# A change to a kernel

A Trainium2 kernel in Tile for eight cores. Each change is traced through the code before it is run; then its result is given, and at the end why.

## The inputs

From the reference program:

~~~python
kernel_name = 'mk_sandwich_d1_jaxref_r4_2e5e98'
~~~

The reference program's inputs, by name, type and shape, before any split over the cores:

~~~text
L0_attn_hidden: bfloat16 [8, 512, 256]
L0_attn_norm1_w: bfloat16 [256]
L0_attn_norm2_w: bfloat16 [256]
L0_attn_g_wq: bfloat16 [256, 256]
L0_attn_g_kv_down: bfloat16 [256, 64]
L0_attn_g_k_up: bfloat16 [64, 64]
L0_attn_g_v_up: bfloat16 [64, 64]
L0_attn_g_wo: bfloat16 [256, 256]
L0_attn_l_wq: bfloat16 [256, 256]
L0_attn_l_wk: bfloat16 [256, 64]
L0_attn_l_wv: bfloat16 [256, 64]
L0_attn_l_wo: bfloat16 [256, 256]
L0_ffn_gate_w: bfloat16 [256, 8]
L0_ffn_w1: bfloat16 [8, 256, 1024]
L0_ffn_w2: bfloat16 [8, 1024, 256]
L0_ffn_w3: bfloat16 [8, 256, 1024]
~~~

## The kernel

This version passes the check below.

~~~python
from contextlib import ExitStack
import numpy as np
import ml_dtypes
from concourse import mybir
import concourse.bass as bass
F = mybir.dt.float32
R = mybir.dt.float32r
B = mybir.dt.bfloat16
ALU = mybir.AluOpType
ACT = mybir.ActivationFunctionType
AX = mybir.AxisListType
CORES = ("core_a", "core_b", "hbm")
def input_shard_spec():
    return {"L0_attn_hidden": (CORES, None, None)}
def _consts():
    pos = np.arange(512, dtype=np.float64)
    f = np.zeros((128, 2176), np.float32)
    r = np.arange(128)
    f[:, 2048:2176] = (r[:, None] // 32 == r[None] // 32) & (r[:, None] % 16 == r[None] % 16)
    f[:, 0:128] = np.eye(128)
    for p in range(128):
        f[p, 128 + 128 + p // 32] = 1.0 / 32.0
    for t in range(5):
        for g in range(4):
            f[4 * t + g, 384 + 128 * t + 32 * g : 384 + 128 * t + 32 * g + 32] = 1.0
    for li, base in enumerate((1e6, 1e4)):
        inv = (1.0 / np.float32(base) ** (np.arange(0, 16, 2, dtype=np.float32) / np.float32(16))).astype(np.float32)
        fr = np.arange(512, dtype=np.float32)[None, :] * inv[:, None]
        c, s = np.cos(fr.astype(np.float64)), np.sin(fr.astype(np.float64))
        tab = np.zeros((32, 512))
        for d in range(16):
            tab[d] = c[d // 2]
            tab[16 + d] = -s[d // 2] if d % 2 == 0 else s[d // 2]
        f[:, 1024 + 512 * li : 1536 + 512 * li] = np.tile(tab, (4, 1))
    k = np.arange(128)[:, None]
    q = np.arange(192)[None, :]
    m = np.zeros((128, 864), np.float32)
    m[:, 320:448] = q[:, :128] > k
    m[:, 448:576] = 1.0
    m[:, 576:704] = np.eye(128)
    m[:, 704:864] = np.arange(160)[None]
    m[:, 0:128] = (q[:, :128] >= k)
    m[:, 128:320] = (q >= k) & (q - k < 64)
    return f, m.astype(ml_dtypes.bfloat16)
def kernel(tc, ins, outs):
    nc = tc.nc
    cf, cm = _consts()
    cf_d = nc.inline_tensor(cf, name="cst_f")
    cm_d = nc.inline_tensor(cm, name="cst_m")
    I = {k[3:]: v for k, v in ins.items()}
    with ExitStack() as es:
        P = es.enter_context(tc.sbuf_pool(name="sb", bufs=1))
        ph = ExitStack()
        Q = ph.enter_context(tc.sbuf_pool(name="at", bufs=1))
        Q2 = ph.enter_context(tc.sbuf_pool(name="at2", bufs=2))
        PS = ph.enter_context(tc.psum_pool(name="ps", bufs=1))
        big = lambda: PS.tile([128, 2, 512], F, name="big", tag="big", bufs=2)
        acc = lambda: PS.tile([128, 512], F, name="acc", tag="acc", bufs=4)
        x = P.tile([128, 4, 256], B, name="x")
        nc.sync.dma_start(out=x[:], in_=I["attn_hidden"][0].rearrange("(t p) d -> p t d", p=128))
        cs = Q.tile([128, 2176], F, name="cs")
        nc.scalar.dma_start(out=cs[:, 0:1024], in_=cf_d[:, 0:1024])
        nw = Q.tile([128, 2, 2], B, name="nw")
        nc.sync.dma_start(out=nw[:, 0, :], in_=I["attn_norm1_w"][:].rearrange("(k p) -> p k", p=128))
        wq_b = Q.tile([128, 2, 2, 256], B, name="wq_b")
        nc.sync.dma_start(out=wq_b[:, 0], in_=I["attn_g_wq"][:, :].rearrange("(k p) n -> p k n", p=128))
        kvd_b = Q.tile([128, 2, 64], B, name="kvd_b")
        nc.sync.dma_start(out=kvd_b[:], in_=I["attn_g_kv_down"][:, :].rearrange("(k p) n -> p k n", p=128))
        up_b = Q.tile([64, 2, 64], B, name="up_b")
        nc.sync.dma_start(out=up_b[:, 0, :], in_=I["attn_g_k_up"][:, :])
        nc.sync.dma_start(out=up_b[:, 1, :], in_=I["attn_g_v_up"][:, :])
        nc.scalar.dma_start(out=cs[:, 1024:2176], in_=cf_d[:, 1024:2176])
        mk = P.tile([128, 864], B, name="mk")
        nc.scalar.dma_start(out=mk[:], in_=cm_d[:, :])
        wo_b = Q.tile([128, 2, 2, 256], B, name="wo_b")
        for li, nm in enumerate(("attn_g_wo", "attn_l_wo")):
            for g in range(4):
                nc.sync.dma_start(out=wo_b[32 * g : 32 * g + 32, li], in_=I[nm][64 * g : 64 * g + 64, :].rearrange("(pr r) n -> r pr n", r=32))
        nc.sync.dma_start(out=nw[:, 1, :], in_=I["attn_norm2_w"][:].rearrange("(k p) -> p k", p=128))
        nc.sync.dma_start(out=wq_b[:, 1], in_=I["attn_l_wq"][:, :].rearrange("(k p) n -> p k n", p=128))
        lkv_b = Q.tile([128, 2, 2, 64], B, name="lkv_b")
        nc.sync.dma_start(out=lkv_b[:, 0], in_=I["attn_l_wk"][:, :].rearrange("(k p) n -> p k n", p=128))
        nc.sync.dma_start(out=lkv_b[:, 1], in_=I["attn_l_wv"][:, :].rearrange("(k p) n -> p k n", p=128))
        w1 = P.tile([128, 8, 2, 1024], B, name="w1")
        w3 = P.tile([128, 8, 2, 1024], B, name="w3")
        w2 = P.tile([128, 8, 8, 256], B, name="w2")
        gw_b = P.tile([128, 2, 8], B, name="gw_b")
        nc.sync.dma_start(out=gw_b[:], in_=I["ffn_gate_w"][:, :].rearrange("(k p) e -> p k e", p=128))
        for e in range(8):
            nc.sync.dma_start(out=w1[:, e], in_=I["ffn_w1"][e].rearrange("(k p) f -> p k f", p=128))
            nc.sync.dma_start(out=w3[:, e], in_=I["ffn_w3"][e].rearrange("(k p) f -> p k f", p=128))
            nc.sync.dma_start(out=w2[:, e], in_=I["ffn_w2"][e].rearrange("(k p) d -> p k d", p=128))
        ident = cs[:, 0:128]
        bias = P.tile([128, 4], F, name="bias")
        nc.vector.memset(bias[:, 0:1], 1e-5)
        nc.vector.memset(bias[:, 1:2], 1e-6)
        nc.vector.memset(bias[:, 2:3], -4.0)
        nwf = Q.tile([128, 2, 2], F, name="nwf")
        wqc = Q.tile([128, 2, 2, 4, 128], R, name="wqc")
        kvd = Q.tile([128, 2, 128], R, name="kvd")
        kupc = Q.tile([64, 128], R, name="kupc")
        vup = Q.tile([64, 64], R, name="vup")
        wkc = Q.tile([128, 2, 128], R, name="wkc")
        wv = Q.tile([128, 2, 64], R, name="wv")
        wo = Q.tile([128, 2, 2, 256], R, name="wo")
        zsum = Q.tile([128, 256], R, name="zsum")
        sel = Q.tile([32, 5, 128], R, name="sel")
        G = nc.gpsimd
        zz = Q.tile([128, 2, 64], F, name="zz")
        G.memset(zz[:], 0.0)
        def rotcols(dst, src):
            G.tensor_copy(dst[:, :, 0:16], src)
            d = dst[:, :, 16:32].rearrange("p n (i two) -> p n i two", two=2)
            s = src.rearrange("p n (i two) -> p n i two", two=2)
            for w in range(2):
                G.tensor_copy(d[:, :, :, w], s[:, :, :, 1 - w])
        def wq_build(li):
            for kt in range(2):
                for t in range(4):
                    src = wq_b[:, li, kt].rearrange("p (g t d) -> p t g d", g=4, t=4)[:, t]
                    rotcols(wqc[:, li, kt, t].rearrange("p (g c) -> p g c", g=4), src)
        G.tensor_copy(kvd[:, :, 0:64], kvd_b[:])
        G.tensor_copy(kvd[:, :, 64:128], zz[:])
        wq_build(0)
        rotcols(kupc[:].rearrange("p (g c) -> p g c", g=4), up_b[:, 0].rearrange("p (g c) -> p g c", g=4))
        G.tensor_copy(vup[:], up_b[:, 1])
        G.tensor_copy(nwf[:, 0], nw[:, 0])
        G.tensor_copy(zsum[:], cs[:, 128:384])
        G.tensor_copy(sel[:], cs[0:32, 384:1024].rearrange("p (t c) -> p t c", t=5))
        psm = Q.tile([128, 128], R, name="psm")
        G.tensor_copy(psm[:], cs[:, 2048:2176])
        vp = Q.tile([128, 2, 4, 4, 48], B, name="vp")
        G.memset(vp[:], 0.0)
        onp = Q.tile([128, 48], B, name="onp")
        G.memset(onp[:], 0.0)
        G.memset(onp[:, 16:32], 1.0)
        G.tensor_copy(wo[:, 0], wo_b[:, 0])
        V = nc.vector
        S = nc.scalar
        def rsq(out, in_, beps, tmp):
            S.activation(out=tmp, in_=in_, func=ACT.Ln, bias=beps)
            S.activation(out=out, in_=tmp, func=ACT.Exp, scale=-0.5)
        def ln_stats(src, nm):
            mv = Q.tile([128, 4, 2], F, name=nm + "_mv")
            for t in range(4):
                st = Q2.tile([128, V.BN_STATS_DIM], F, name="bnst")
                V.bn_stats(out=st[:], in_=src[:, t, :])
                V.bn_aggr(out=mv[:, t, :], in_=st[:])
            return mv
        tmp4 = P.tile([128, 4], F, name="tmp4")
        mv = ln_stats(x, "ln0")
        rstd = Q.tile([128, 4], F, name="rstd0")
        rsq(rstd[:], mv[:, :, 1], bias[:, 0:1], tmp4[:])
        ms = Q.tile([128, 4], F, name="ms0")
        V.tensor_mul(ms[:], rstd[:], rstd[:])
        V.tensor_mul(ms[:], ms[:], mv[:, :, 1])
        r1 = Q.tile([128, 4], F, name="r1")
        rsq(r1[:], ms[:], bias[:, 1:2], tmp4[:])
        s1 = Q.tile([128, 4], F, name="s1")
        V.tensor_mul(s1[:], r1[:], rstd[:])
        h = P.tile([128, 4, 256], F, name="h")
        xn = P.tile([128, 4, 256], F, name="xn")
        for t in range(4):
            V.tensor_scalar(xn[:, t], x[:, t], mv[:, t, 0:1], s1[:, t : t + 1], ALU.subtract, ALU.mult)
        for t in range(4):
            V.tensor_scalar(h[:, t], x[:, t], mv[:, t, 0:1], rstd[:, t : t + 1], ALU.subtract, ALU.mult)
        def layer(li, xn, h):
            xt = Q.tile([128, 2, 512], R, name="xt", tag="xt")
            for kt in range(2):
                ps = acc()
                for t in range(4):
                    nc.tensor.transpose(ps[:, 128 * t : 128 * t + 128], xn[:, t, 128 * kt : 128 * kt + 128], ident)
                if kt == 0:
                    S.activation(out=xt[:, kt], in_=ps[:], func=ACT.Copy, scale=nwf[:, li, kt : kt + 1])
                else:
                    V.tensor_scalar(xt[:, kt], ps[:], nwf[:, li, kt : kt + 1], None, ALU.mult)
            tab = cs[:, 1024 + 512 * li : 1536 + 512 * li]
            if li == 0:
                psl = acc()
                for kt in range(2):
                    nc.tensor.matmul(psl[:], kvd[:, kt], xt[:, kt], start=kt == 0, stop=kt == 1)
                latT = Q.tile([64, 512], R, name="latT")
                S.activation(out=latT[:], in_=psl[0:64], func=ACT.Copy)
            qb = []
            for pr in range(2):
                b = big()
                for tt in range(2):
                    for kt in range(2):
                        nc.tensor.matmul(b[:, tt], wqc[:, li, kt, 2 * pr + tt], xt[:, kt], start=kt == 0, stop=kt == 1)
                qb.append(b)
            kb = acc()
            if li == 0:
                nc.tensor.matmul(kb[:], kupc[:], latT[:], start=True, stop=True)
            else:
                for kt in range(2):
                    nc.tensor.matmul(kb[:], wkc[:, kt], xt[:, kt], start=kt == 0, stop=kt == 1)
            ss = acc()
            qcr = Q.tile([128, 5, 512], R, name="qc", tag="qc")
            qc = qcr[:].bitcast(F)
            sk = Q2.tile([128, 512], R, name="sq", tag="sq", bufs=3)
            S.activation(out=sk[:], in_=kb[:], func=ACT.Square)
            nc.tensor.matmul(ss[:], zsum[:, 112:240], sk[:], start=True, stop=False)
            kc = Q2.tile([128, 512], R, name="kc", bufs=1)
            V.tensor_mul(kc[:], kb[:], tab)
            kr = acc()
            nc.tensor.matmul(kr[:], psm[:], kc[:], start=True, stop=True)
            V.tensor_copy(qcr[:, 4], kr[:])
            for pr in range(2):
                for tt in range(2):
                    sq = Q2.tile([128, 512], R, name="sq", tag="sq", bufs=3)
                    S.activation(out=sq[:], in_=qb[pr][:, tt], func=ACT.Square)
                    nc.tensor.matmul(ss[:], zsum[:, 128 - 4 * (2 * pr + tt) : 256 - 4 * (2 * pr + tt)], sq[:], start=False, stop=pr == 1 and tt == 1)
                V.tensor_mul(qcr[:, 2 * pr : 2 * pr + 2], qb[pr][:], tab.unsqueeze(1).to_broadcast([128, 2, 512]))
            order = [4, 0, 1, 2, 3]
            rt = Q.tile([32, 512], F, name="rt", tag="rt")
            rs = Q.tile([32, 512], R, name="rs", tag="rs")
            S.activation(out=rt[:], in_=ss[0:32], func=ACT.Ln, bias=bias[0:32, 1:2])
            S.activation(out=rs[:], in_=rt[:], func=ACT.Exp, scale=-0.5)
            psv = acc()
            for t in range(4):
                if li == 0:
                    nc.tensor.matmul(psv[:, 64 * t : 64 * t + 64], latT[:, 128 * t : 128 * t + 128], vup[:], start=True, stop=True)
                else:
                    for kt in range(2):
                        nc.tensor.matmul(psv[:, 64 * t : 64 * t + 64], xt[:, kt, 128 * t : 128 * t + 128], wv[:, kt], start=kt == 0, stop=kt == 1)
            S.activation(out=vp[:, li, :, :, 16:32], in_=psv[:, 0:256].rearrange("p (t g d) -> p t g d", t=4, g=4), func=ACT.Copy)
            for t in order:
                bc = acc()
                nc.tensor.matmul(bc[:], sel[0:20, t], rs[0:20], start=True, stop=True)
                V.tensor_mul(qcr[:, t], qc[:, t], bc[:])
            at = Q.tile([128, 2, 512], R, name="at", tag="at")
            for pr in range(2):
                num, den = acc(), acc()
                for tt in range(2):
                    t = 2 * pr + tt
                    wid = (512, 384, 256, 128) if li == 0 else (192, 192, 192, 128)
                    pt = [Q2.tile([128, 4, wid[j]], B, name="pt%d" % j) for j in range(4)]
                    for j in range(4):
                        q0 = 128 * j
                        q1 = 512 if li == 0 else min(512, q0 + 192)
                        for gp in range(2):
                            sc = big()
                            for gg in range(2):
                                g = 2 * gp + gg
                                r = slice(32 * g, 32 * g + 32)
                                nc.tensor.matmul(sc[:, gg, q0:q1], qcr[r, 4, q0 : q0 + 128], qcr[r, t, q0:q1], start=True, stop=True)
                            gs = slice(2 * gp, 2 * gp + 2)
                            S.activation(out=pt[j][:, gs], in_=sc[:, :, q0:q1], func=ACT.Exp, bias=bias[:, 2:3], scale=0.25)
                        if li == 0:
                            m, q2 = mk[:, 0:128], q0 + 128
                        else:
                            m, q2 = mk[:, 128 : 128 + q1 - q0], q1
                        V.tensor_mul(pt[j][:, :, 0 : q2 - q0], pt[j][:, :, 0 : q2 - q0], m.unsqueeze(1).to_broadcast([128, 4, q2 - q0]))
                    for dst, w in ((num, None), (den, onp)):
                        for j in range(4):
                            q0 = 128 * j
                            q1 = 512 if li == 0 else min(512, q0 + 192)
                            for g in range(4):
                                lo = 16 if tt == 0 else 0
                                lhs = (vp[:, li, j, g, lo : lo + 32] if w is None else w[:, lo : lo + 32])
                                first = tt == 0 and j == 0
                                if li == 0 or not first:
                                    nc.tensor.matmul(dst[32 * g : 32 * g + 32, q0:q1], lhs, pt[j][:, g], start=first, stop=tt == 1 and j == 3, skip_group_check=True)
                                else:
                                    nc.tensor.matmul(dst[32 * g : 32 * g + 32, q0:q1], lhs, pt[j][:, g], start=True, stop=False, skip_group_check=True)
                rec = Q2.tile([128, 512], F, name="rec", bufs=1)
                V.reciprocal(rec[:], den[:])
                V.tensor_mul(at[:, pr], num[:], rec[:])
            for half in range(2):
                po = acc()
                for t2 in range(2):
                    t = 2 * half + t2
                    for pr in range(2):
                        nc.tensor.matmul(po[:, 256 * t2 : 256 * t2 + 256], at[:, pr, 128 * t : 128 * t + 128], wo[:, li, pr], start=pr == 0, stop=pr == 1)
                V.tensor_add(h[:, 2 * half : 2 * half + 2], h[:, 2 * half : 2 * half + 2], po[:].rearrange("p (t d) -> p t d", t=2))
        layer(0, xn, h)
        wq_build(1)
        for kt in range(2):
            rotcols(wkc[:, kt].rearrange("p (g c) -> p g c", g=4), lkv_b[:, 0, kt].rearrange("p (g c) -> p g c", g=4))
        G.tensor_copy(wv[:], lkv_b[:, 1])
        G.tensor_copy(nwf[:, 1], nw[:, 1])
        G.tensor_copy(wo[:, 1], wo_b[:, 1])
        ss1 = Q.tile([128, 4], F, name="ss1")
        sqj = Q.tile([128, 256], F, name="sqj")
        for t in range(4):
            S.activation(out=sqj[:], in_=h[:, t], func=ACT.Square, accum_out=ss1[:, t : t + 1])
        V.tensor_scalar(ss1[:], ss1[:], 1.0 / 256.0, None, ALU.mult)
        r2 = Q.tile([128, 4], F, name="r2")
        rsq(r2[:], ss1[:], bias[:, 1:2], tmp4[:])
        for t in range(4):
            V.tensor_scalar(xn[:, t], h[:, t], r2[:, t : t + 1], None, ALU.mult)
        layer(1, xn, h)
        def ln_apply(out, src, mv, rs_):
            for t in range(4):
                V.tensor_scalar(out[:, t], src[:, t], mv[:, t, 0:1], rs_[:, t : t + 1], ALU.subtract, ALU.mult)
        mv1 = ln_stats(h, "ln1")
        rs1 = Q.tile([128, 4], F, name="rs1")
        rsq(rs1[:], mv1[:, :, 1], bias[:, 0:1], tmp4[:])
        ln_apply(h, h, mv1, rs1)
        V.tensor_add(h[:], h[:], x[:])
        mv2 = ln_stats(h, "ln2")
        rs2 = Q.tile([128, 4], F, name="rs2")
        rsq(rs2[:], mv2[:, :, 1], bias[:, 0:1], tmp4[:])
        ln_apply(xn, h, mv2, rs2)
        xsb = P.tile([128, 4, 256], B, name="xsb")
        S.activation(out=xsb[:], in_=xn[:], func=ACT.Copy)
        gw = P.tile([128, 2, 8], F, name="gw")
        G.tensor_copy(gw[:], gw_b[:])
        xsT = Q.tile([128, 2, 512], F, name="xsT", tag="xt")
        for kt in range(2):
            ps = acc()
            for t in range(4):
                nc.tensor.transpose(ps[:, 128 * t : 128 * t + 128], xn[:, t, 128 * kt : 128 * kt + 128], ident)
            if kt == 0:
                S.activation(out=xsT[:, kt], in_=ps[:], func=ACT.Copy)
            else:
                V.tensor_copy(xsT[:, kt], ps[:])
        pl = acc()
        for t in range(4):
            for kt in range(2):
                nc.tensor.matmul(pl[:, 8 * t : 8 * t + 8], xsT[:, kt, 128 * t : 128 * t + 128], gw[:, kt], start=kt == 0, stop=kt == 1)
        lg = P.tile([128, 4, 8], F, name="lg")
        V.tensor_copy(lg[:], pl[:, 0:32].rearrange("p (t e) -> p t e", t=4))
        mx = P.tile([128, 4, 8], F, name="mx")
        mi = P.tile([128, 4, 8], mybir.dt.uint32, name="mi")
        for t in range(4):
            V.max(out=mx[:, t], in_=lg[:, t])
            V.max_index(out=mi[:, t], in_max=mx[:, t], in_values=lg[:, t])
        mif = P.tile([128, 4, 2], F, name="mif")
        V.tensor_copy(mif[:], mi[:, :, 0:2])
        iota8 = mk[:, 704:712].unsqueeze(1).to_broadcast([128, 4, 8])
        oh1 = P.tile([128, 4, 8], F, name="oh1")
        oh2 = P.tile([128, 4, 8], F, name="oh2")
        V.tensor_tensor(oh1[:], iota8, mif[:, :, 0:1].to_broadcast([128, 4, 8]), ALU.is_equal)
        V.tensor_tensor(oh2[:], iota8, mif[:, :, 1:2].to_broadcast([128, 4, 8]), ALU.is_equal)
        selb = P.tile([128, 4, 8], B, name="selb")
        V.tensor_add(selb[:], oh1[:], oh2[:])
        pp = acc()
        for t in range(4):
            for u in range(t + 1):
                nc.tensor.matmul(pp[:, 8 * t : 8 * t + 8], mk[:, 320:448] if u == t else mk[:, 448:576], selb[:, u], start=u == 0, stop=u == t)
        dl = P.tile([128, 4, 1], F, name="dl")
        V.tensor_sub(dl[:], mx[:, :, 1:2], mx[:, :, 0:1])
        S.activation(out=dl[:], in_=dl[:], func=ACT.Exp)
        g1 = P.tile([128, 4, 1], F, name="g1")
        V.tensor_scalar(g1[:], dl[:], 1.0, None, ALU.add)
        V.reciprocal(g1[:], g1[:])
        V.tensor_mul(dl[:], dl[:], g1[:])
        gm = P.tile([128, 4, 8], F, name="gm")
        gmb = P.tile([128, 4, 8], B, name="gmb")
        V.tensor_mul(oh1[:], oh1[:], g1[:].to_broadcast([128, 4, 8]))
        V.tensor_mul(oh2[:], oh2[:], dl[:].to_broadcast([128, 4, 8]))
        V.tensor_add(gmb[:], oh1[:], oh2[:])
        posm = P.tile([128, 4, 8], F, name="posm")
        V.scalar_tensor_tensor(posm[:], pp[:, 0:32].rearrange("p (t e) -> p t e", t=4), 1.0, selb[:], ALU.add, ALU.mult)
        V.tensor_scalar(posm[:], posm[:], -1.0, None, ALU.add)
        ph.close()
        W2 = es.enter_context(tc.sbuf_pool(name="wk", bufs=2, reuse_waits="tile"))
        PA = es.enter_context(tc.psum_pool(name="pa", bufs=1))
        oacc = [PA.tile([128, 2, 256], F, name="oacc%d" % i) for i in range(2)]
        CAP = 160
        ib = mk[:, 576:704]
        hts, ohs = [], []
        yB = None
        def combine(c, first, last):
            ct, yb = c
            for t in range(4):
                nc.tensor.matmul(oacc[t // 2][:, t % 2], ct[:, 128 * t : 128 * t + 128], yb[:], start=first and t % 2 == 0, stop=last, skip_group_check=True)
        for e in range(8):
            oh = W2.tile([128, 4, CAP], B, name="oh", tag="oh", bufs=8)
            for t in range(4):
                V.tensor_scalar(oh[:, t], mk[:, 704:864], posm[:, t, e : e + 1], None, ALU.is_equal)
            ohs.append(oh)
            xg = PA.tile([128, 2, CAP], F, name="xg", tag="m", bufs=2)
            for kt in range(2):
                for t in range(4):
                    nc.tensor.matmul(xg[:, kt], xsb[:, t, 128 * kt : 128 * kt + 128], oh[:, t], start=t == 0, stop=t == 3)
            xgb = W2.tile([128, 2, CAP], B, name="xgb")
            S.activation(out=xgb[:], in_=xg[:], func=ACT.Copy)
            hT = W2.tile([128, 8, CAP], B, name="hT", tag="hT", bufs=8)
            hts.append(hT)
            for f0 in (0, 3, 6):
                nf = min(3, 8 - f0)
                pa = PA.tile([128, 3, CAP], F, name="pa", tag="pa", bufs=2)
                pb = PA.tile([128, 3, CAP], F, name="pb", tag="pb", bufs=2)
                for dst, w in ((pa, w1), (pb, w3)):
                    for f in range(nf):
                        for kt in range(2):
                            c0 = 128 * (f0 + f)
                            nc.tensor.matmul(dst[:, f], w[:, e, kt, c0 : c0 + 128], xgb[:, kt], start=kt == 0, stop=kt == 1)
                sa = W2.tile([128, 3, CAP], B, name="sa")
                S.activation(out=sa[:, 0:nf], in_=pa[:, 0:nf], func=ACT.Silu)
                V.tensor_mul(hT[:, f0 : f0 + nf], sa[:, 0:nf], pb[:, 0:nf])
            ctp = PA.tile([128, 512], B, name="ctp", tag="m", bufs=2)
            for t in range(4):
                nc.tensor.transpose(ctp[:, 128 * t : 128 * t + 128], oh[:, t, 0:128], ib)
            ct = W2.tile([128, 512], B, name="ct")
            V.tensor_copy(ct[:], ctp[:])
            yp = PA.tile([128, 257], F, name="yp", tag="m", bufs=2)
            for t in range(4):
                nc.tensor.matmul(yp[:, 256:257], oh[:, t, 0:128], gmb[:, t, e : e + 1], start=t == 0, stop=t == 3)
            for f in range(8):
                nc.tensor.matmul(yp[:, 0:256], hT[:, f, 0:128], w2[:, e, f], start=f == 0, stop=f == 7, skip_group_check=True)
            gs = W2.tile([128, 1], F, name="gs")
            V.tensor_copy(gs[:], yp[:, 256:257])
            yb = W2.tile([128, 256], B, name="yb")
            S.activation(out=yb[:], in_=yp[:, 0:256], func=ACT.Copy, scale=gs[:])
            combine((ct, yb), e == 0, False)
            if e % 4 == 3:
                es4 = range(e - 3, e + 1)
                ctp = PA.tile([128, 512], B, name="ctp", tag="m", bufs=2)
                for t in range(4):
                    for k4, ee in enumerate(es4):
                        nc.tensor.transpose(ctp[32 * k4 : 32 * k4 + 32, 128 * t : 128 * t + 128], ohs[ee][:, t, 128:160], ib)
                ct = W2.tile([128, 512], B, name="ct")
                V.tensor_copy(ct[:], ctp[:])
                yp = PA.tile([128, 257], F, name="yp", tag="m", bufs=2)
                for t in range(4):
                    for k4, ee in enumerate(es4):
                        nc.tensor.matmul(yp[32 * k4 : 32 * k4 + 32, 256:257], ohs[ee][:, t, 128:160], gmb[:, t, ee : ee + 1], start=t == 0, stop=t == 3, skip_group_check=True)
                for f in range(8):
                    for k4, ee in enumerate(es4):
                        nc.tensor.matmul(yp[32 * k4 : 32 * k4 + 32, 0:256], hts[ee][:, f, 128:160], w2[:, ee, f], start=f == 0, stop=f == 7, skip_group_check=True)
                gs = W2.tile([128, 1], F, name="gs")
                V.tensor_copy(gs[:], yp[:, 256:257])
                yb = W2.tile([128, 256], B, name="yb")
                S.activation(out=yb[:], in_=yp[:, 0:256], func=ACT.Copy, scale=gs[:])
                combine((ct, yb), False, e == 7)
        mv3 = P.tile([128, 4, 2], F, name="mv3")
        for t in range(4):
            st = W2.tile([128, V.BN_STATS_DIM], F, name="bnst")
            V.bn_stats(out=st[:], in_=oacc[t // 2][:, t % 2])
            V.bn_aggr(out=mv3[:, t, :], in_=st[:])
        rs3 = P.tile([128, 4], F, name="rs3")
        rsq(rs3[:], mv3[:, :, 1], bias[:, 0:1], tmp4[:])
        yo = P.tile([128, 4, 256], B, name="yo")
        for t in range(4):
            V.tensor_scalar(xn[:, t], oacc[t // 2][:, t % 2], mv3[:, t, 0:1], rs3[:, t : t + 1], ALU.subtract, ALU.mult)
        V.tensor_add(yo[:], xn[:], h[:])
        every = W2.tile([128, 8, 1024], B, name="every", bufs=1)
        with tc.collective(replica_groups=[list(range(8))], shared_outs=[every[:]], sems=1) as cc:
            (recv,) = cc.sems
            cc.remote_dma_broadcast_einops(every[:], yo[:].rearrange("p t d -> p (t d)"), remote_sem=recv, repeat="R p f -> S p R f")
            cc.wait_inc(recv, 16, acquire=[every[:]])
        nc.sync.dma_start(out=outs[0][:, :, :].rearrange("b (t p) d -> p b t d", p=128), in_=every[:].rearrange("p b (t d) -> p b t d", t=4))
~~~

## The check

Each version is built for the chip and then run in the instruction-level simulator with its race detector on. The run must end, and the outputs must be finite and agree with the reference within bounds. A version can fail by a data race, a semaphore race, a deadlock, NaN or inf, wrong values, a read of memory that it has not written, or a refusal by the build. The simulator fills memory that was never written with NaN and refuses most reads of bytes that still belong to an earlier tile. Tile gives a tile its slot at its first write; tiles of one tag take their slots in the order in which the code first writes them, while other ready work may be reordered; a deadlock over slots is found when the kernel is built. The race detector takes semaphore waits and drains, with what follows from them, as order. Queue order serves between TensorE's matmuls and transposes, except in the row-tile case below; on another engine it does not order a compute instruction's write after an earlier compute instruction's read, whatever the distance. It also counts as data races, when nothing orders them, two engines on one PSUM bank and 32-partition quadrant, reads included; two matmuls from different row tiles of one tiling mode into one bank and quadrant; and two Pool instructions in which different Q7 cores both read or both write the same 16 partitions, the cores being counted from each operand's start partition. A wait on an engine's compute instruction covers its earlier compute instructions. Most reads of SBUF or PSUM bytes last written under another tensor's name are refused, padding included.

## Change 1, to the kernel above

~~~diff
--- before.py
+++ after.py
@@ -13,16 +13,16 @@
 def input_shard_spec():
     return {"L0_attn_hidden": (CORES, None, None)}
 def _consts():
-    pos = np.arange(512, dtype=np.float64)
-    f = np.zeros((128, 2176), np.float32)
     r = np.arange(128)
-    f[:, 2048:2176] = (r[:, None] // 32 == r[None] // 32) & (r[:, None] % 16 == r[None] % 16)
+    f = np.zeros((128, 512), np.float32)
     f[:, 0:128] = np.eye(128)
-    for p in range(128):
-        f[p, 128 + 128 + p // 32] = 1.0 / 32.0
+    f[r, 128 + 128 + r // 32] = 1.0 / 32.0
+    f[:, 384:512] = (r[:, None] // 32 == r[None] // 32) & (r[:, None] % 16 == r[None] % 16)
+    sel = np.zeros((32, 640), np.float32)
     for t in range(5):
         for g in range(4):
-            f[4 * t + g, 384 + 128 * t + 32 * g : 384 + 128 * t + 32 * g + 32] = 1.0
+            sel[4 * t + g, 128 * t + 32 * g : 128 * t + 32 * g + 32] = 1.0
+    tabs = np.zeros((128, 1024), np.float32)
     for li, base in enumerate((1e6, 1e4)):
         inv = (1.0 / np.float32(base) ** (np.arange(0, 16, 2, dtype=np.float32) / np.float32(16))).astype(np.float32)
         fr = np.arange(512, dtype=np.float32)[None, :] * inv[:, None]
@@ -31,7 +31,7 @@
         for d in range(16):
             tab[d] = c[d // 2]
             tab[16 + d] = -s[d // 2] if d % 2 == 0 else s[d // 2]
-        f[:, 1024 + 512 * li : 1536 + 512 * li] = np.tile(tab, (4, 1))
+        tabs[:, 512 * li : 512 * li + 512] = np.tile(tab, (4, 1))
     k = np.arange(128)[:, None]
     q = np.arange(192)[None, :]
     m = np.zeros((128, 864), np.float32)
@@ -41,13 +41,16 @@
     m[:, 704:864] = np.arange(160)[None]
     m[:, 0:128] = (q[:, :128] >= k)
     m[:, 128:320] = (q >= k) & (q - k < 64)
-    return f, m.astype(ml_dtypes.bfloat16)
+    return f, sel, tabs, m.astype(ml_dtypes.bfloat16)
 def kernel(tc, ins, outs):
     nc = tc.nc
-    cf, cm = _consts()
+    cf, cs_, ctb, cm = _consts()
     cf_d = nc.inline_tensor(cf, name="cst_f")
+    csel_d = nc.inline_tensor(cs_, name="cst_s")
+    ctab_d = nc.inline_tensor(ctb, name="cst_t")
     cm_d = nc.inline_tensor(cm, name="cst_m")
     I = {k[3:]: v for k, v in ins.items()}
+    G, V, S, T = nc.gpsimd, nc.vector, nc.scalar, nc.tensor
     with ExitStack() as es:
         P = es.enter_context(tc.sbuf_pool(name="sb", bufs=1))
         ph = ExitStack()
@@ -56,22 +59,29 @@
         PS = ph.enter_context(tc.psum_pool(name="ps", bufs=1))
         big = lambda: PS.tile([128, 2, 512], F, name="big", tag="big", bufs=2)
         acc = lambda: PS.tile([128, 512], F, name="acc", tag="acc", bufs=4)
+        S.preload_act_table_set("natural_log_exp_and_others")
         x = P.tile([128, 4, 256], B, name="x")
-        nc.sync.dma_start(out=x[:], in_=I["attn_hidden"][0].rearrange("(t p) d -> p t d", p=128))
-        cs = Q.tile([128, 2176], F, name="cs")
-        nc.scalar.dma_start(out=cs[:, 0:1024], in_=cf_d[:, 0:1024])
+        xv = I["attn_hidden"][0].rearrange("(t p) d -> p t d", p=128)
+        nc.sync.dma_start(out=x[:, 0:2], in_=xv[:, 0:2])
+        S.dma_start(out=x[:, 2:4], in_=xv[:, 2:4])
+        wq_b = Q.tile([128, 2, 2, 256], B, name="wq_b")
+        nc.sync.dma_start(out=wq_b[:, 0], in_=I["attn_g_wq"][:, :].rearrange("(k p) n -> p k n", p=128))
+        cs = Q.tile([128, 512], R, name="cs")
+        G.dma_start(out=cs[:], in_=cf_d[:, :])
+        kvd_b = Q.tile([128, 2, 64], B, name="kvd_b")
+        nc.sync.dma_start(out=kvd_b[:], in_=I["attn_g_kv_down"][:, :].rearrange("(k p) n -> p k n", p=128))
         nw = Q.tile([128, 2, 2], B, name="nw")
         nc.sync.dma_start(out=nw[:, 0, :], in_=I["attn_norm1_w"][:].rearrange("(k p) -> p k", p=128))
-        wq_b = Q.tile([128, 2, 2, 256], B, name="wq_b")
-        nc.sync.dma_start(out=wq_b[:, 0], in_=I["attn_g_wq"][:, :].rearrange("(k p) n -> p k n", p=128))
-        kvd_b = Q.tile([128, 2, 64], B, name="kvd_b")
-        nc.sync.dma_start(out=kvd_b[:], in_=I["attn_g_kv_down"][:, :].rearrange("(k p) n -> p k n", p=128))
         up_b = Q.tile([64, 2, 64], B, name="up_b")
         nc.sync.dma_start(out=up_b[:, 0, :], in_=I["attn_g_k_up"][:, :])
         nc.sync.dma_start(out=up_b[:, 1, :], in_=I["attn_g_v_up"][:, :])
-        nc.scalar.dma_start(out=cs[:, 1024:2176], in_=cf_d[:, 1024:2176])
+        tabs = Q.tile([128, 2, 512], F, name="tabs")
+        S.dma_start(out=tabs[:, 0], in_=ctab_d[:, 0:512])
+        sel = Q.tile([32, 5, 128], R, name="sel")
+        G.dma_start(out=sel[:], in_=csel_d[:, :].rearrange("p (t c) -> p t c", t=5))
         mk = P.tile([128, 864], B, name="mk")
-        nc.scalar.dma_start(out=mk[:], in_=cm_d[:, :])
+        S.dma_start(out=mk[:], in_=cm_d[:, :])
+        S.dma_start(out=tabs[:, 1], in_=ctab_d[:, 512:1024])
         wo_b = Q.tile([128, 2, 2, 256], B, name="wo_b")
         for li, nm in enumerate(("attn_g_wo", "attn_l_wo")):
             for g in range(4):
@@ -90,55 +100,52 @@
             nc.sync.dma_start(out=w1[:, e], in_=I["ffn_w1"][e].rearrange("(k p) f -> p k f", p=128))
             nc.sync.dma_start(out=w3[:, e], in_=I["ffn_w3"][e].rearrange("(k p) f -> p k f", p=128))
             nc.sync.dma_start(out=w2[:, e], in_=I["ffn_w2"][e].rearrange("(k p) d -> p k d", p=128))
-        ident = cs[:, 0:128]
+        ident = cs[:, 0:128].bitcast(F)
+        zsum = cs[:, 128:384]
+        psm = cs[:, 384:512]
         bias = P.tile([128, 4], F, name="bias")
-        nc.vector.memset(bias[:, 0:1], 1e-5)
-        nc.vector.memset(bias[:, 1:2], 1e-6)
-        nc.vector.memset(bias[:, 2:3], -4.0)
+        V.memset(bias[:, 0:1], 1e-5)
+        V.memset(bias[:, 1:2], 1e-6)
+        V.memset(bias[:, 2:3], -4.0)
+        V.memset(bias[:, 3:4], 1e-11)
         nwf = Q.tile([128, 2, 2], F, name="nwf")
-        wqc = Q.tile([128, 2, 2, 4, 128], R, name="wqc")
+        wqc = Q.tile([128, 2, 4, 2, 128], R, name="wqc")
         kvd = Q.tile([128, 2, 128], R, name="kvd")
         kupc = Q.tile([64, 128], R, name="kupc")
         vup = Q.tile([64, 64], R, name="vup")
         wkc = Q.tile([128, 2, 128], R, name="wkc")
         wv = Q.tile([128, 2, 64], R, name="wv")
         wo = Q.tile([128, 2, 2, 256], R, name="wo")
-        zsum = Q.tile([128, 256], R, name="zsum")
-        sel = Q.tile([32, 5, 128], R, name="sel")
-        G = nc.gpsimd
         zz = Q.tile([128, 2, 64], F, name="zz")
+        vp = Q.tile([128, 2, 4, 4, 48], B, name="vp")
+        onp = Q.tile([128, 48], B, name="onp")
         G.memset(zz[:], 0.0)
-        def rotcols(dst, src):
-            G.tensor_copy(dst[:, :, 0:16], src)
-            d = dst[:, :, 16:32].rearrange("p n (i two) -> p n i two", two=2)
-            s = src.rearrange("p n (i two) -> p n i two", two=2)
-            for w in range(2):
-                G.tensor_copy(d[:, :, :, w], s[:, :, :, 1 - w])
-        def wq_build(li):
-            for kt in range(2):
-                for t in range(4):
-                    src = wq_b[:, li, kt].rearrange("p (g t d) -> p t g d", g=4, t=4)[:, t]
-                    rotcols(wqc[:, li, kt, t].rearrange("p (g c) -> p g c", g=4), src)
-        G.tensor_copy(kvd[:, :, 0:64], kvd_b[:])
-        G.tensor_copy(kvd[:, :, 64:128], zz[:])
-        wq_build(0)
-        rotcols(kupc[:].rearrange("p (g c) -> p g c", g=4), up_b[:, 0].rearrange("p (g c) -> p g c", g=4))
-        G.tensor_copy(vup[:], up_b[:, 1])
-        G.tensor_copy(nwf[:, 0], nw[:, 0])
-        G.tensor_copy(zsum[:], cs[:, 128:384])
-        G.tensor_copy(sel[:], cs[0:32, 384:1024].rearrange("p (t c) -> p t c", t=5))
-        psm = Q.tile([128, 128], R, name="psm")
-        G.tensor_copy(psm[:], cs[:, 2048:2176])
-        vp = Q.tile([128, 2, 4, 4, 48], B, name="vp")
         G.memset(vp[:], 0.0)
-        onp = Q.tile([128, 48], B, name="onp")
         G.memset(onp[:], 0.0)
         G.memset(onp[:, 16:32], 1.0)
+        G.tensor_copy(kvd[:, :, 64:128], zz[:])
+        def rotcols(dst, src):
+            d = dst.rearrange("p a n (h c) -> p a n h c", h=2)
+            G.tensor_copy(d[:, :, :, 0], src)
+            dr = d[:, :, :, 1].rearrange("p a n (i two) -> p a n i two", two=2)
+            sr = src.rearrange("p a n (i two) -> p a n i two", two=2)
+            for w in range(2):
+                G.tensor_copy(dr[:, :, :, :, w], sr[:, :, :, :, 1 - w])
+        def wq_build(li):
+            rotcols(
+                wqc[:, li].rearrange("p t k (g c) -> p t (k g) c", g=4),
+                wq_b[:, li].rearrange("p k (g t d) -> p t (k g) d", g=4, t=4),
+            )
+        def v4(ap):
+            return ap.rearrange("p (a g c) -> p a g c", a=1, g=4)
+        wq_build(0)
+        G.tensor_copy(kvd[:, :, 0:64], kvd_b[:])
+        G.tensor_copy(nwf[:, 0], nw[:, 0])
+        rotcols(v4(kupc[:]), v4(up_b[:, 0]))
+        G.tensor_copy(vup[:], up_b[:, 1])
         G.tensor_copy(wo[:, 0], wo_b[:, 0])
-        V = nc.vector
-        S = nc.scalar
-        def rsq(out, in_, beps, tmp):
-            S.activation(out=tmp, in_=in_, func=ACT.Ln, bias=beps)
+        def rsq(out, in_, beps, tmp, scale=1.0):
+            S.activation(out=tmp, in_=in_, func=ACT.Ln, bias=beps, scale=scale)
             S.activation(out=out, in_=tmp, func=ACT.Exp, scale=-0.5)
         def ln_stats(src, nm):
             mv = Q.tile([128, 4, 2], F, name=nm + "_mv")
@@ -148,135 +155,146 @@
                 V.bn_aggr(out=mv[:, t, :], in_=st[:])
             return mv
         tmp4 = P.tile([128, 4], F, name="tmp4")
+        tmp4b = P.tile([128, 4], F, name="tmp4b")
         mv = ln_stats(x, "ln0")
+        s1 = Q.tile([128, 4], F, name="s1")
+        rsq(s1[:], mv[:, :, 1], bias[:, 3:4], tmp4b[:], 1.0 + 1e-6)
         rstd = Q.tile([128, 4], F, name="rstd0")
         rsq(rstd[:], mv[:, :, 1], bias[:, 0:1], tmp4[:])
-        ms = Q.tile([128, 4], F, name="ms0")
-        V.tensor_mul(ms[:], rstd[:], rstd[:])
-        V.tensor_mul(ms[:], ms[:], mv[:, :, 1])
-        r1 = Q.tile([128, 4], F, name="r1")
-        rsq(r1[:], ms[:], bias[:, 1:2], tmp4[:])
-        s1 = Q.tile([128, 4], F, name="s1")
-        V.tensor_mul(s1[:], r1[:], rstd[:])
         h = P.tile([128, 4, 256], F, name="h")
         xn = P.tile([128, 4, 256], F, name="xn")
         for t in range(4):
             V.tensor_scalar(xn[:, t], x[:, t], mv[:, t, 0:1], s1[:, t : t + 1], ALU.subtract, ALU.mult)
         for t in range(4):
-            V.tensor_scalar(h[:, t], x[:, t], mv[:, t, 0:1], rstd[:, t : t + 1], ALU.subtract, ALU.mult)
+            G.tensor_scalar(h[:, t], x[:, t], mv[:, t, 0:1], rstd[:, t : t + 1], ALU.subtract, ALU.mult)
         def layer(li, xn, h):
             xt = Q.tile([128, 2, 512], R, name="xt", tag="xt")
             for kt in range(2):
                 ps = acc()
                 for t in range(4):
-                    nc.tensor.transpose(ps[:, 128 * t : 128 * t + 128], xn[:, t, 128 * kt : 128 * kt + 128], ident)
+                    T.transpose(ps[:, 128 * t : 128 * t + 128], xn[:, t, 128 * kt : 128 * kt + 128], ident)
                 if kt == 0:
                     S.activation(out=xt[:, kt], in_=ps[:], func=ACT.Copy, scale=nwf[:, li, kt : kt + 1])
                 else:
                     V.tensor_scalar(xt[:, kt], ps[:], nwf[:, li, kt : kt + 1], None, ALU.mult)
-            tab = cs[:, 1024 + 512 * li : 1536 + 512 * li]
+            tab = tabs[:, li]
             if li == 0:
                 psl = acc()
                 for kt in range(2):
-                    nc.tensor.matmul(psl[:], kvd[:, kt], xt[:, kt], start=kt == 0, stop=kt == 1)
+                    T.matmul(psl[:], kvd[:, kt], xt[:, kt], start=kt == 0, stop=kt == 1)
                 latT = Q.tile([64, 512], R, name="latT")
                 S.activation(out=latT[:], in_=psl[0:64], func=ACT.Copy)
             qb = []
+            kb = acc()
+            if li == 1:
+                for kt in range(2):
+                    T.matmul(kb[:], wkc[:, kt], xt[:, kt], start=kt == 0, stop=kt == 1)
             for pr in range(2):
                 b = big()
                 for tt in range(2):
                     for kt in range(2):
-                        nc.tensor.matmul(b[:, tt], wqc[:, li, kt, 2 * pr + tt], xt[:, kt], start=kt == 0, stop=kt == 1)
+                        T.matmul(b[:, tt], wqc[:, li, 2 * pr + tt, kt], xt[:, kt], start=kt == 0, stop=kt == 1)
                 qb.append(b)
-            kb = acc()
-            if li == 0:
-                nc.tensor.matmul(kb[:], kupc[:], latT[:], start=True, stop=True)
-            else:
-                for kt in range(2):
-                    nc.tensor.matmul(kb[:], wkc[:, kt], xt[:, kt], start=kt == 0, stop=kt == 1)
+                if li == 0 and pr == 0:
+                    T.matmul(kb[:], kupc[:], latT[:], start=True, stop=True)
             ss = acc()
             qcr = Q.tile([128, 5, 512], R, name="qc", tag="qc")
             qc = qcr[:].bitcast(F)
-            sk = Q2.tile([128, 512], R, name="sq", tag="sq", bufs=3)
-            S.activation(out=sk[:], in_=kb[:], func=ACT.Square)
-            nc.tensor.matmul(ss[:], zsum[:, 112:240], sk[:], start=True, stop=False)
             kc = Q2.tile([128, 512], R, name="kc", bufs=1)
             V.tensor_mul(kc[:], kb[:], tab)
             kr = acc()
-            nc.tensor.matmul(kr[:], psm[:], kc[:], start=True, stop=True)
-            V.tensor_copy(qcr[:, 4], kr[:])
+            T.matmul(kr[:], psm, kc[:], start=True, stop=True)
+            srcs = [(4, kb[:])] + [(2 * pr + tt, qb[pr][:, tt]) for pr in range(2) for tt in range(2)]
+            for i, (t, src) in enumerate(srcs):
+                sq = Q2.tile([128, 512], R, name="sq", tag="sq", bufs=3)
+                S.activation(out=sq[:], in_=src, func=ACT.Square)
+                off = 128 - 4 * t
+                T.matmul(ss[:], zsum[:, off : off + 128], sq[:], start=i == 0, stop=i == 4)
             for pr in range(2):
-                for tt in range(2):
-                    sq = Q2.tile([128, 512], R, name="sq", tag="sq", bufs=3)
-                    S.activation(out=sq[:], in_=qb[pr][:, tt], func=ACT.Square)
-                    nc.tensor.matmul(ss[:], zsum[:, 128 - 4 * (2 * pr + tt) : 256 - 4 * (2 * pr + tt)], sq[:], start=False, stop=pr == 1 and tt == 1)
                 V.tensor_mul(qcr[:, 2 * pr : 2 * pr + 2], qb[pr][:], tab.unsqueeze(1).to_broadcast([128, 2, 512]))
-            order = [4, 0, 1, 2, 3]
+                if pr == 0:
+                    V.tensor_copy(qcr[:, 4], kr[:])
             rt = Q.tile([32, 512], F, name="rt", tag="rt")
             rs = Q.tile([32, 512], R, name="rs", tag="rs")
             S.activation(out=rt[:], in_=ss[0:32], func=ACT.Ln, bias=bias[0:32, 1:2])
             S.activation(out=rs[:], in_=rt[:], func=ACT.Exp, scale=-0.5)
+            def norm(t):
+                bc = acc()
+                T.matmul(bc[:], sel[0:20, t], rs[0:20], start=True, stop=True)
+                V.tensor_mul(qcr[:, t], qc[:, t], bc[:])
+            norm(4)
+            norm(0)
             psv = acc()
             for t in range(4):
                 if li == 0:
-                    nc.tensor.matmul(psv[:, 64 * t : 64 * t + 64], latT[:, 128 * t : 128 * t + 128], vup[:], start=True, stop=True)
+                    T.matmul(psv[:, 64 * t : 64 * t + 64], latT[:, 128 * t : 128 * t + 128], vup[:], start=True, stop=True)
                 else:
                     for kt in range(2):
-                        nc.tensor.matmul(psv[:, 64 * t : 64 * t + 64], xt[:, kt, 128 * t : 128 * t + 128], wv[:, kt], start=kt == 0, stop=kt == 1)
-            S.activation(out=vp[:, li, :, :, 16:32], in_=psv[:, 0:256].rearrange("p (t g d) -> p t g d", t=4, g=4), func=ACT.Copy)
-            for t in order:
-                bc = acc()
-                nc.tensor.matmul(bc[:], sel[0:20, t], rs[0:20], start=True, stop=True)
-                V.tensor_mul(qcr[:, t], qc[:, t], bc[:])
+                        T.matmul(psv[:, 64 * t : 64 * t + 64], xt[:, kt, 128 * t : 128 * t + 128], wv[:, kt], start=kt == 0, stop=kt == 1)
+            V.tensor_copy(vp[:, li, :, :, 16:32], psv[:, 0:256].rearrange("p (t g d) -> p t g d", t=4, g=4))
             at = Q.tile([128, 2, 512], R, name="at", tag="at")
-            for pr in range(2):
-                num, den = acc(), acc()
-                for tt in range(2):
-                    t = 2 * pr + tt
-                    wid = (512, 384, 256, 128) if li == 0 else (192, 192, 192, 128)
-                    pt = [Q2.tile([128, 4, wid[j]], B, name="pt%d" % j) for j in range(4)]
-                    for j in range(4):
-                        q0 = 128 * j
-                        q1 = 512 if li == 0 else min(512, q0 + 192)
-                        for gp in range(2):
-                            sc = big()
-                            for gg in range(2):
-                                g = 2 * gp + gg
-                                r = slice(32 * g, 32 * g + 32)
-                                nc.tensor.matmul(sc[:, gg, q0:q1], qcr[r, 4, q0 : q0 + 128], qcr[r, t, q0:q1], start=True, stop=True)
-                            gs = slice(2 * gp, 2 * gp + 2)
-                            S.activation(out=pt[j][:, gs], in_=sc[:, :, q0:q1], func=ACT.Exp, bias=bias[:, 2:3], scale=0.25)
-                        if li == 0:
-                            m, q2 = mk[:, 0:128], q0 + 128
-                        else:
-                            m, q2 = mk[:, 128 : 128 + q1 - q0], q1
-                        V.tensor_mul(pt[j][:, :, 0 : q2 - q0], pt[j][:, :, 0 : q2 - q0], m.unsqueeze(1).to_broadcast([128, 4, q2 - q0]))
-                    for dst, w in ((num, None), (den, onp)):
-                        for j in range(4):
-                            q0 = 128 * j
-                            q1 = 512 if li == 0 else min(512, q0 + 192)
-                            for g in range(4):
-                                lo = 16 if tt == 0 else 0
-                                lhs = (vp[:, li, j, g, lo : lo + 32] if w is None else w[:, lo : lo + 32])
-                                first = tt == 0 and j == 0
-                                if li == 0 or not first:
-                                    nc.tensor.matmul(dst[32 * g : 32 * g + 32, q0:q1], lhs, pt[j][:, g], start=first, stop=tt == 1 and j == 3, skip_group_check=True)
-                                else:
-                                    nc.tensor.matmul(dst[32 * g : 32 * g + 32, q0:q1], lhs, pt[j][:, g], start=True, stop=False, skip_group_check=True)
-                rec = Q2.tile([128, 512], F, name="rec", bufs=1)
-                V.reciprocal(rec[:], den[:])
-                V.tensor_mul(at[:, pr], num[:], rec[:])
+            wid = (512, 384, 256, 128) if li == 0 else (192, 192, 192, 128)
+            nd = {}
+            def score(t, j):
+                q0, w = 128 * j, wid[j]
+                pt = Q2.tile([128, 4, w], B, name="pt%d" % j)
+                per = 1 if w > 256 else 2
+                for blk in range(2 // per):
+                    sc = big()
+                    for u in range(per):
+                        for b in range(2):
+                            g = 2 * b + u if per == 2 else 2 * blk + b
+                            r = slice(32 * g, 32 * g + 32)
+                            T.matmul(sc[:, b, u * w : u * w + w], qcr[r, 4, q0 : q0 + 128], qcr[r, t, q0 : q0 + w], start=True, stop=True)
+                    if per == 2:
+                        S.activation(out=pt[:].rearrange("p (b u) w -> p b (u w)", b=2), in_=sc[:, :, 0 : 2 * w], func=ACT.Exp, bias=bias[:, 2:3], scale=0.25)
+                    else:
+                        S.activation(out=pt[:, 2 * blk : 2 * blk + 2], in_=sc[:, :, 0:w], func=ACT.Exp, bias=bias[:, 2:3], scale=0.25)
+                if li == 0:
+                    m, mw = mk[:, 0:128], 128
+                else:
+                    m, mw = mk[:, 128 : 128 + w], w
+                V.tensor_mul(pt[:, :, 0:mw], pt[:, :, 0:mw], m.unsqueeze(1).to_broadcast([128, 4, mw]))
+                return pt
+            def pv(t, j, pt):
+                pr, tt = t // 2, t % 2
+                q0, w = 128 * j, wid[j]
+                if (tt, j) == (0, 0):
+                    nd[pr] = (acc(), acc())
+                lo = 16 if tt == 0 else 0
+                for i in range(2):
+                    for g in range(4):
+                        lhs = vp[:, li, j, g, lo : lo + 32] if i == 0 else onp[:, lo : lo + 32]
+                        T.matmul(nd[pr][i][32 * g : 32 * g + 32, q0 : q0 + w], lhs, pt[:, g], start=(tt, j) == (0, 0), stop=(tt, j) == (1, 3), skip_group_check=True)
+                if (tt, j) == (1, 3):
+                    num, den = nd[pr]
+                    ld = Q2.tile([128, 512], F, name="ld", bufs=1)
+                    rec = Q2.tile([128, 512], F, name="rec", bufs=1)
+                    S.activation(out=ld[:], in_=den[:], func=ACT.Ln)
+                    S.activation(out=rec[:], in_=ld[:], func=ACT.Exp, scale=-1.0)
+                    V.tensor_mul(at[:, pr], num[:], rec[:])
+            LAG = 2
+            pend = []
+            for t in range(4):
+                for j in range(4):
+                    pend.append((t, j, score(t, j)))
+                    if j == 1 and t < 3:
+                        norm(t + 1)
+                    if len(pend) > LAG:
+                        pv(*pend.pop(0))
+            for a in pend:
+                pv(*a)
             for half in range(2):
                 po = acc()
                 for t2 in range(2):
                     t = 2 * half + t2
                     for pr in range(2):
-                        nc.tensor.matmul(po[:, 256 * t2 : 256 * t2 + 256], at[:, pr, 128 * t : 128 * t + 128], wo[:, li, pr], start=pr == 0, stop=pr == 1)
+                        T.matmul(po[:, 256 * t2 : 256 * t2 + 256], at[:, pr, 128 * t : 128 * t + 128], wo[:, li, pr], start=pr == 0, stop=pr == 1)
                 V.tensor_add(h[:, 2 * half : 2 * half + 2], h[:, 2 * half : 2 * half + 2], po[:].rearrange("p (t d) -> p t d", t=2))
         layer(0, xn, h)
         wq_build(1)
         for kt in range(2):
-            rotcols(wkc[:, kt].rearrange("p (g c) -> p g c", g=4), lkv_b[:, 0, kt].rearrange("p (g c) -> p g c", g=4))
+            rotcols(v4(wkc[:, kt]), v4(lkv_b[:, 0, kt]))
         G.tensor_copy(wv[:], lkv_b[:, 1])
         G.tensor_copy(nwf[:, 1], nw[:, 1])
         G.tensor_copy(wo[:, 1], wo_b[:, 1])
@@ -284,9 +302,8 @@
         sqj = Q.tile([128, 256], F, name="sqj")
         for t in range(4):
             S.activation(out=sqj[:], in_=h[:, t], func=ACT.Square, accum_out=ss1[:, t : t + 1])
-        V.tensor_scalar(ss1[:], ss1[:], 1.0 / 256.0, None, ALU.mult)
         r2 = Q.tile([128, 4], F, name="r2")
-        rsq(r2[:], ss1[:], bias[:, 1:2], tmp4[:])
+        rsq(r2[:], ss1[:], bias[:, 1:2], tmp4[:], 1.0 / 256.0)
         for t in range(4):
             V.tensor_scalar(xn[:, t], h[:, t], r2[:, t : t + 1], None, ALU.mult)
         layer(1, xn, h)
@@ -366,6 +383,7 @@
             ct, yb = c
             for t in range(4):
                 nc.tensor.matmul(oacc[t // 2][:, t % 2], ct[:, 128 * t : 128 * t + 128], yb[:], start=first and t % 2 == 0, stop=last, skip_group_check=True)
+        S.preload_act_table_set("silu_and_others")
         for e in range(8):
             oh = W2.tile([128, 4, CAP], B, name="oh", tag="oh", bufs=8)
             for t in range(4):
@@ -431,6 +449,7 @@
             st = W2.tile([128, V.BN_STATS_DIM], F, name="bnst")
             V.bn_stats(out=st[:], in_=oacc[t // 2][:, t % 2])
             V.bn_aggr(out=mv3[:, t, :], in_=st[:])
+        S.preload_act_table_set("natural_log_exp_and_others")
         rs3 = P.tile([128, 4], F, name="rs3")
         rsq(rs3[:], mv3[:, :, 1], bias[:, 0:1], tmp4[:])
         yo = P.tile([128, 4, 256], B, name="yo")
~~~

### Trace

1. Hunks in order.
 - `_consts`: one table becomes three, `f` [128,512], `sel` [32,640], `tabs` [128,1024].
 - Loads: `x` in two DMAs, `cs` and `sel` as float32r from `G`, `tabs` from `S`; `zsum` and `psm` become views of `cs`.
 - Weights: `wqc` is relaid [li, t, kt], and `rotcols` gains a dimension.
 - Statistics: `s1` from one Ln/Exp with `bias[:, 3:4]`; `h` moves to `G`.
 - `layer`: `kb` moves, squares loop over `srcs`, `norm(t)` is spread out, `psv` is evacuated by `V`.
 - Scores: `score(t, j)` packs groups into `big` banks (two per bank when `w <= 256`); `pv` runs with a lag of 2; the reciprocal becomes Ln and Exp.
 - `ss1` scaling is folded into `rsq`; table preloads are added.

2. Constants. `zsum` is `cs[:, 128:384]`, and `f[r, 128 + 128 + r // 32]` places 1/32 at columns 256 to 259, which is zsum column 128 + p//32, as before. `off = 128 - 4 * t` gives 112 for t=4, matching the old `112:240`, and 128 for t=0. `psm` sits at 384:512, where the block pattern is written. The values agree.

3. Is a float32 source into a float32r tile legal by DMA? The Trainium skill's page on DMA says a float32r destination always casts and that casts belong to the GpSimd queue. `G.dma_start(out=cs[:], ...)` and `G.dma_start(out=sel[:], ...)` are both on that queue. `tabs` is F to F from `S`, with no cast. `ident` is a bitcast of the same bytes, and 0 and 1 survive rounding.

4. `rotcols` indices. The target `wqc[:, li]` as `p t (k g) c`: k steps 128, g steps 32, so (k g) merges since 4*32 = 128. The source has k step 256 and g step 64, so it merges too. The rotated copy is partitions plus t=4, n=8, i=8: three free dimensions. The matmul reads `wqc[:, li, 2 * pr + tt, kt]`, the same t and kt. `v4` supplies a=1 for `kupc` and `wkc`. Consistent.

5. `s1`. The old value is rstd / sqrt(var*rstd² + 1e-6) with rstd² = 1/(var + 1e-5). Multiplying out gives 1/sqrt(var + 1e-6*var + 1e-11). The new Ln uses scale 1 + 1e-6 and bias 1e-11, and `V.memset(bias[:, 3:4], 1e-11)` writes that column. Equal.

6. Slots of `acc` (4). In layer 0 the first writes go ps0, ps1, psl, kb, kr, ss, bc4, bc0, psv, bc1, then num and den. kr needs only ps0's slot, freed by the xt evacuation; ss takes ps1's; bc4 takes psl's after latT. For the pair change, (2,1) is appended, `norm(3)` takes a slot, then `pv(1,3)` closes pair 0, and pair 1's num and den are written later. At most num, den and a passing bc are held. `pt%d` has two slots, and `pend` holds at most three entries with different j, so no cycle forms.

7. `big` banks in `score`. The tile is [128, 2, 512] fp32, so each b is one 2 KiB bank. Layer 0, j=0: w=512, per=1, `g = 2 * blk + b`. blk 0 puts g=0 in bank 0 and g=1 in bank 1; blk 1 takes the other slot. One row group per bank, and reuse of a slot waits for the Exp that read it. The same holds at j=1, w=384.

8. Layer 0, j=2: w=256, per=2, one `sc`. `g = 2 * b + u`. Trips: u=0,b=0: g=0, rows 0:32, into `sc[:, 0, 0:256]`; u=0,b=1: g=2, rows 64:96, into `sc[:, 1, 0:256]`; u=1,b=0: g=1, rows 32:64, into `sc[:, 0, 256:512]`; u=1,b=1: g=3, rows 96:128, into `sc[:, 1, 256:512]`. So bank 0 takes g=0 and g=1, bank 1 takes g=2 and g=3. The columns are disjoint and fit the 512-word bank, and each matmul is complete alone, so clearing bits loses no sum.

9. Question: does anything order the g=0 matmul before the g=1 matmul on bank 0? The operands are `qcr[r, 4, ...]` with `r = slice(32 * g, 32 * g + 32)`, K=32, so they start at partitions 0 and 32: row tiles 0 and 1 of the same 32-row mode. The output is all 128 partitions, hence all four quadrants of the bank. The Trainium skill's page on PSUM warns that different row tiles cannot access one bank at the same time, that software must synchronise them, and that such pairs raise the collision error or give wrong sums.

10. Candidates for an order. Between the two stands only the g=2 matmul on TensorE, itself from another row tile. The first cross-engine event is the Exp, which reads the whole `sc` after all four. The inputs `qcr` 4 and t come from `norm` long before and are the same for all g. Tile gives two TensorE writes into one tile only queue order, and by the check queue order does not serve across row tiles. No line closes this.

11. Extent. j=3 in layer 0 (w=128) and every j in layer 1 (w=192 or 128) take the same path, so the pair recurs for every t. The old code kept one group per bank: `sc[:, gg, q0:q1]` with `g = 2 * gp + gg`. The packing is what is new.

12. Remaining places. `pv` uses K=128 stationary operands at partitions 0, with column tiles 32g: one row tile, so the shared num and den banks are in order. The Exp input `sc[:, :, 0 : 2 * w]` reads only columns written, and (b u) ordering in `pt` gives group 2b+u, which matches. Mask and widths: layer 0 masks 128 columns; layer 1 uses w. `den` is a sum of exponentials, so Ln gets positive input. `G.tensor_scalar` for `h` has SBUF operands only. No second fault appears.

13. Weighing. The unordered row-tile pair of steps 8 to 10 is in the program on every schedule and reached in layer 0 at t=0, j=2. Arithmetic, slots and operand legality closed. The forecast is that the race detector reports a PSUM conflict between two score matmuls in one bank.

Verdict before the run: it fails with a data race (chance of passing: 5 in 100).

### Result

The version failed with a data race.

~~~text
concourse.bass_interp.WorkerRaceCondition: Worker process crashed during simulation: 1 (exit code 1), 2 (exit code 1), 3 (exit code 1), 4 (exit code 1), 5 (exit code 1), 6 (exit code 1), 7 (exit code 1), 8 (exit code 1)
Worker 1 raised bass_rust.PsumBankConflict: PSUM bank conflict (core 0): PE WRITE(big_328) and the earlier PE WRITE(big_328) both use PSUM bank 4, partitions 0-31, and nothing orders them: the earlier instruction is PE instruction #51 and engine PE is only synchronized with PE instructions through #38. PSUM collision: two Tensor Engine matmuls from different row tiles (stationary operands at SBUF partitions 0 and 32, tiling mode 32x128) write the same PSUM bank quadrant (partitions 0-127 and 0-127) without ordering. The PE array runs different row tiles of one tiling mode concurrently; on trn2 [cut]
Prior Instruction I-329 :  PE Matmult wait:S[Activation_88]>=16 out=[dt.float32@big_328_set:[[1024, 128], [1, 256]]] in=[dt.float32r@qc_264_set+256:[[2560, 32], [1, 256]], dt.float32r@qc_264_set+2304:[[2560, 32], [1, 128]]] start_tensor_calc=True stop_tensor_calc=True tile_size=(32, 128) tile_position=(0, 0)  layer=timed_kernel
Current Instruction I-331 :  PE Matmult out=[dt.float32@big_328_set+256:[[1024, 128], [1, 256]]] in=[dt.float32r@qc_264_set+82176:[[2560, 32], [1, 256]], dt.float32r@qc_264_set+84224:[[2560, 32], [1, 128]]] start_tensor_calc=True stop_tensor_calc=True tile_size=(32, 128) tile_position=(32, 0)  layer=timed_kernel
Prior Instruction Traceback:
File "kernel.py", line 294, in kernel
layer(0, xn, h)
File "kernel.py", line 280, in layer
pend.append((t, j, score(t, j)))
File "kernel.py", line 248, in score
T.matmul(sc[:, b, u * w : u * w + w], qcr[r, 4, q0 : q0 + 128], qcr[r, t, q0 : q0 + w], start=True, stop=True)
~~~

## Trying a fix

Steps 8 to 10 found this: I-329 and I-331 are the g=0 and g=1 matmuls into bank 0 of `sc` (PSUM bank 4). The line `per = 1 if w > 256 else 2` set it off; a repair must give each row tile its own bank.

~~~diff
--- before.py
+++ after.py
@@ -239,5 +239,5 @@
                 q0, w = 128 * j, wid[j]
                 pt = Q2.tile([128, 4, w], B, name="pt%d" % j)
-                per = 1 if w > 256 else 2
+                per = 1
                 for blk in range(2 // per):
                     sc = big()
~~~

With `per` at 1, `g = 2 * blk + b` puts one group in each bank at every width, and the Exp reads exactly columns 0:w before its slot is reused. The two `big` slots are still enough, since no score tile outlives its Exp. The lag of 2, spread norms, split loads and Ln/Exp reciprocal stay. The remaining risk is a fault hidden behind this early stop, perhaps in the Pool work or the preloads; none was found in the code. Chance of passing: 88 in 100.

The patched version passed the check.

The run confirms that one score group per bank clears the conflict and that the check finds no second fault in the patched version; it does not test the packed Exp and its `(b u)` order from step 12. The patched version was not run on a chip. The patch cures the fault and gives up the packing at `w` 128 to 256, leaving the `per == 2` arms dead. "must give each row tile its own bank" is too strong: a semaphore wait between them, or packing different `j` of one group in a bank, also serves.

## Why change 1 failed

The deciding rule is in the message and in the Trainium skill's PSUM page: different row tiles of one tiling mode may not be in one bank and quadrant together, and queue order does not separate them. Before the change, `g = 2 * gp + gg` with `sc[:, gg, q0:q1]` kept one group per bank. The hazard is real on the chip: the page reports a measured error 1004 for such pairs at four or more fp32 columns, and these are 256 wide.

The trace in hindsight. The forecast before the run was right, and steps 8 to 10 decided it. The recount confirms 112 for `off` at t=4, the 1e-11 bias, and (1,3) popped when (2,1) is appended. The patched version keeps the lines of steps 2 to 5, the `acc` and `pt%d` slots of step 6 and the reciprocal of step 12, so its pass supports them together; no run tested any of them alone.

To carry over. When score matmuls with K=32 operands at different start partitions are packed into one PSUM tile to save evacuations, list the row group of every matmul per bank and quadrant; where two row groups share a bank and quadrant, put a semaphore wait between them or give them different banks, since disjoint columns do not separate row tiles.
